# A change to a kernel

A Trainium2 kernel in raw Bass. Each change is traced through the code before it is run; then its result is given, and at the end why.

## The inputs

The reference program's inputs, by name, type and shape:

~~~text
x: float32 [2, 512, 512]
ctx_2048: float32 [2, 1024, 512]
mask_BxS2_bk0: bool [2, 1024]
L0_attn_wq: float32 [512, 2048]
L0_attn_wk: float32 [512, 512]
L0_attn_wv: float32 [512, 128]
L0_attn_wo: float32 [512, 512]
L0_ffn_Wg: float32 [2, 512, 8]
L0_ffn_bg: float32 [2, 8]
L0_ffn_Wup: float32 [6, 512, 256]
L0_ffn_bup: float32 [6, 256]
L0_ffn_Wsw: float32 [6, 256, 256]
L0_ffn_bsw: float32 [6, 256]
L0_ffn_Wdn: float32 [6, 256, 512]
L0_ffn_bdn: float32 [6, 512]
L0_ffn_Wsu: float32 [512, 512]
L0_ffn_bsu: float32 [512]
L0_ffn_Wsa: float32 [256, 256]
L0_ffn_bsa: float32 [256]
L0_ffn_Wsd: float32 [512, 512]
L0_ffn_bsd: float32 [512]
L1_attn_W_Q: float32 [16, 512, 128]
L1_attn_W_K: float32 [16, 512, 128]
L1_attn_W_V: float32 [16, 512, 128]
L1_attn_W_O: float32 [16, 128, 512]
L1_attn_b_Q: float32 [16, 128]
L1_attn_b_K: float32 [16, 128]
L1_attn_b_V: float32 [16, 128]
L1_attn_b_O: float32 [512]
L1_ffn_W1: float32 [7, 512, 512]
L1_ffn_Wg: float32 [7, 512, 512]
L1_ffn_W2: float32 [7, 512, 512]
L1_ffn_Ws1: float32 [512, 512]
L1_ffn_Wsg: float32 [512, 512]
L1_ffn_Ws2: float32 [512, 512]
L1_ffn_gate_w: float32 [512, 7]
L1_ffn_gate_b: float32 [7]
L1_ffn_biases: float32 [7]
~~~

## The kernel

This version passes the check below. Parts that the changes do not touch are left out, as marked.

~~~python
from contextlib import ExitStack
import numpy as np
import concourse.bass as bass
from concourse import mybir
ALU = mybir.AluOpType
ACT = mybir.ActivationFunctionType
AX = mybir.AxisListType
F32 = mybir.dt.float32
F16 = mybir.dt.float16
F32R = mybir.dt.float32r
BF16 = mybir.dt.bfloat16
U8 = mybir.dt.uint8
I32 = mybir.dt.int32
U32 = mybir.dt.uint32
P = 128
B, S, D = 2, 512, 512
NT = B * S // P
KD = D // P
QT = S // P
S2 = 1024
CT = S2 // P
H = 16
DQK = 128
KVH = 4
REP = H // KVH
DV = D // H
# ... lines 27 to 29 left out
SLOTS = 5
# ... lines 31 to 33 left out
XS = 2.0 ** 5
WS = 2.0 ** 8
PS_ = 2.0 ** 10
# ... lines 37 to 39 left out
def need(engine, sem, value):
    if isinstance(value, int) and value <= 0:
        return
    engine.wait_ge(sem, value)
# ... lines 44 to 60 left out
        self.ident = self.sb(ctx, "ident", [P, P], F32)
        self.identb = self.sb(ctx, "identb", [P, P], BF16)
        self.eps = self.sb(ctx, "eps", [P, 1], F32)
        self.PS = ctx.enter_context(nc.psum_tensor("PS", [P, 8, 512], F32))
# ... lines 65 to 71 left out
    def sb(self, ctx, name, shape, dt):
        self.n += 1
        return ctx.enter_context(self.nc.sbuf_tensor(f"{name}_{self.n}", shape, dt))
# ... lines 75 to 91 left out
    def place(self, names, at=0):
# ... lines 93 to 99 left out
class Norm:
# ... lines 101 to 104 left out
        self.XTh, self.XTl, self.scale = to or (c.XTh, c.XTl, XS)
# ... lines 106 to 137 left out
    def normalize(self, act, t):
        act.wait_ge(self.shift_done, t + 1)
        self.c.nc.scalar.activation(self.X[:, t, :], self.X[:, t, :], ACT.Identity, bias=self.shift[:, t:t + 1],
                                    scale=self.rstd[:, t:t + 1]).then_inc(self.normed, 1)
    def bank(self, t):
        return self.c.PS[:, self.banks[t % len(self.banks)], :]
    def turn(self, pe, t):
# ... lines 145 to 149 left out
        for k in range(KD):
            cols = slice(k * P, (k + 1) * P)
# ... lines 152 to 241 left out
class Gate:
    BANK = 5
# ... lines 244 to 246 left out
        self.XTh, self.XTl, _ = c.wide
# ... lines 248 to 261 left out
        self.exp_done = c.sem(ctx, "gate_exp")
# ... lines 263 to 322 left out
        sb = lambda name, shape, dt=F32: c.sb(ctx, name, shape, dt)
# ... lines 324 to 326 left out
        self.before32, self.before, self.ones = sb("before32", [P, P + NT + 1]), sb("before", [P, P], BF16), sb("ones", [P, P], BF16)
# ... lines 328 to 346 left out
class Router:
    BANK = 5
# ... lines 349 to 357 left out
        self.small, self.before, self.ones = of.small, of.before, of.ones
        n = self.Q
        sb = lambda name, shape, dt=F32: c.sb(ctx, name, shape, dt)
# ... lines 361 to 366 left out
        self.slot, self.order = sb("slot", [P, NT, n]), sb("order", [P, NT, n])
# ... lines 368 to 375 left out
        self.ft, self.first, self.eq7, self.bt = take([n, 8]), take([n, n]), take([n, n]), take([n, n])
# ... lines 377 to 393 left out
        self.step, self.shifted, self.exp_done = sem("route_step"), sem("shifted"), sem("gate_exp")
# ... lines 395 to 415 left out
    def counts(self, pe):
        c, n = self.c, self.Q
        bank = c.PS[:, self.BANK, :]
# ... lines 419 to 446 left out
    def copy(self, act, b):
        act.wait_ge(self.products_done, b + 1)
        self.c.nc.scalar.activation(self.gT[:, b, :], self.c.PS[0:self.Q, 6 + b, :], ACT.Copy,
                                    scale=1.0 / (XS * WS)).then_inc(self.copied, 1)
# ... lines 451 to 486 left out
    def place(self, dve, between):
        v, n = self.c.nc.vector, self.Q
        link = lambda i: self.link(dve, i)
        bank = self.c.PS[:, self.BANK, :]
# ... lines 491 to 543 left out
    def name(self, dve):
        v, bank = self.c.nc.vector, self.c.PS[:, self.BANK, :]
# ... lines 546 to 583 left out
def phase_ffn1(c, W, gate, **end):
# ... lines 585 to 588 left out
    with ExitStack() as ctx:
        sb = lambda name, shape, dt=F32: c.sb(ctx, name, shape, dt)
# ... lines 591 to 673 left out
        def _(pe):
# ... lines 675 to 750 left out
            for j in range(TILES):
                slot = pe.value_load(route.ring[0:1, j:j + 1], min_val=0, max_val=SLOTS - 1)
# ... lines 753 to 770 left out
        def _(act):
            def split_hi(n):
                slot, i = split_at(n)
# ... lines 774 to 785 left out
            def x_high(j):
                act.wait_ge(x_turned, j + 1)
                need(act, up2_done, KD + j - 1)
                nc.scalar.activation(th[:, j % 2], c.PS[:, XTU, :].rearrange("p (k q) -> p k q", k=KD), ACT.Copy,
                                     scale=XS).then_inc(x_hi, 1)
# ... lines 791 to 798 left out
            def put(j):
                act.wait_ge(down_done, j + 1)
                need(act, summed, 16 * (j - 1))
                nc.scalar.activation(yo[:, j % 2, :], c.PS[:, 4 + j % 2, :], ACT.Copy,
                                     scale=route.by_slot[:, j:j + 1]).then_inc(out_done, 1)
# ... lines 804 to 837 left out
        def _(dve):
            def split_lo(n):
                slot, i = split_at(n)
# ... lines 841 to 952 left out
def phase_ffn0(c, W, weights, gates, Y, front, **end):
    nc = c.nc
    XTh, XTl, _ = c.wide
# ... lines 956 to 959 left out
    N = ROUNDS * NE
    BR = 72
    with ExitStack() as ctx:
# ... lines 963 to 998 left out
        def at(buffer, m):
# ... lines 1000 to 1051 left out
        def _(pe):
# ... lines 1053 to 1058 left out
            def up(n, q, ms):
                pe.wait_ge(w_lo, CH * n + LAST[0])
                for m in ms:
                    b, mt = divmod(m, M0)
# ... lines 1063 to 1069 left out
            def second(n, q):
                pe.wait_ge(w_lo, CH * n + LAST[1])
                for m in range(UP):
                    b, mt = divmod(m, M0)
# ... lines 1074 to 1085 left out
            def down(n, q, b=None):
                final = isinstance(n, int) and n % NE == NE - 1
# ... lines 1088 to 1226 left out
        def _(dve):
# ... lines 1228 to 1253 left out
            def add(n, e, t, dst):
                first = isinstance(e, int) and e == 0
# ... lines 1256 to 1316 left out
class Attn1Front:
# ... lines 1318 to 1326 left out
        self.Vh, self.Vl, self.q32, self.Pr = weights.place([
            ("Vh", [P, NT, self.W], F16), ("Vl", [P, NT, self.W], F16), ("q32", [P, 2, 2, S], F32), ("Pr", [P, QT, S], F32)])
# ... lines 1329 to 1335 left out
    def load(self, sp, g, i):
        for h in range(self.GH):
            cols = slice(h * DQK, (h + 1) * DQK)
# ... lines 1339 to 1356 left out
    def weight_lo(self, dve, g, i):
        dve.wait_ge(self.w_hi, 4 * g + i + 1)
        flat = lambda a: a[:].rearrange("p k n -> p (k n)")
        self.c.nc.vector.scalar_tensor_tensor(out=flat(self.low[i]), in0=flat(self.stage[i]), scalar=WS, in1=flat(self.high[i]),
                                              op0=ALU.mult, op1=ALU.subtract).then_inc(self.w_lo, 1)
# ... lines 1362 to 1367 left out
    def v_high(self, act, g, t, bank):
        act.wait_ge(self.v_done, NT * g + t + 1)
        self.c.nc.scalar.activation(self.Vh[:, t, :], self.c.PS[:, bank, :], ACT.Copy, scale=1.0 / WS).then_inc(self.v_hi, 1)
    def v_low(self, dve, g, t, bank):
        dve.wait_ge(self.v_hi, NT * g + t + 1)
        self.c.nc.vector.scalar_tensor_tensor(out=self.Vl[:, t, :], in0=self.c.PS[:, bank, :], scalar=1.0 / WS,
                                              in1=self.Vh[:, t, :], op0=ALU.mult, op1=ALU.subtract).then_inc(self.v_lo, 1)
class Cross1Front:
    GS = 4
    R = 3 * DV
    MS = 32.0
    def __init__(self, c, ctx):
# ... lines 1380 to 1383 left out
        KS, QS, Vh, Vl, self.tri, self.triT = Region(c, c.nc.sbuf_usable_end // 32 * 32 - size, size).place(names)
        self.KS, self.QS, self.Vh, self.Vl = [KS], [QS], [Vh], [Vl]
        sem = lambda name: ctx.enter_context(c.nc.semaphore(f"cross1_{name}"))
        self.stack_in = [sem(f"stack{g}_in") for g in range(B * H // self.GS)]
        self.values_in = [sem(f"values{b}_in") for b in range(B)]
    def load_keys(self, sp, g):
        b, h4 = divmod(g, H // self.GS)
        for n, part in enumerate((0, 1, 0)):
            src = self.c.ctxT[part][b].rearrange("(k f p) s -> f p k s", f=4, p=DV)[h4]
            sp.dma_start(self.KS[g][n * DV:(n + 1) * DV], src).then_inc(self.stack_in[g], 16)
        sp.dma_start(self.KS[g][self.R:self.R + 2].rearrange("p h s -> p (h s)").bitcast(F32),
                     self.c.inp["c_shift"]).then_inc(self.stack_in[g], 16)
    def load_queries(self, sp, g):
        b, h4 = divmod(g, H // self.GS)
        rows = slice(h4 * DV, (h4 + 1) * DV)
        for n, part in enumerate((self.c.XTh, self.c.XTh, self.c.XTl)):
            sp.dma_start(self.QS[g][n * DV:(n + 1) * DV], part[rows, :, b * S:(b + 1) * S]).then_inc(self.stack_in[g], 16)
# ... lines 1401 to 1403 left out
def phase_attn1(c, front, cross, **end):
# ... lines 1405 to 1409 left out
    SC = 1.0 / float(np.sqrt(DQK)) / (XS * XS)
    with ExitStack() as ctx:
        sb = lambda name, shape, dt: c.sb(ctx, name, shape, dt)
# ... lines 1413 to 1417 left out
        Vh, Vl, q32, Pr = front.Vh, front.Vl, front.q32, front.Pr
# ... lines 1419 to 1423 left out
        PTh = sb("PTh", [P, 2, KD, S], F16)
        PTl = sb("PTl", [P, 2, KD, S], F16)
# ... lines 1426 to 1435 left out
        exp_done, inv_done, norm_done = sem("exp_done"), sem("inv_done"), sem("norm_done")
        t_done, pt_hi, pt_lo = sem("t_done"), sem("pt_hi"), sem("pt_lo")
        z_done, z_act, z_lo = sem("z_done"), sem("z_act"), sem("z_lo")
# ... lines 1439 to 1457 left out
        def _(pool):
            def z_part(g, u, uu):
# ... lines 1460 to 1462 left out
                nc.gpsimd.tensor_tensor(Zl[:, hh, to], z32[:, uu % 2, :], Zh[:, hh, to], ALU.subtract).then_inc(z_lo, 1)
# ... lines 1464 to 1473 left out
        def _(pe):
# ... lines 1475 to 1506 left out
            def values(u, uu):
# ... lines 1508 to 1516 left out
                last.then_inc(z_done, 1)
            def output(g, t):
# ... lines 1519 to 1532 left out
                if isinstance(g, int) and g == NG - 1 and t >= 3:
                    if t == 3:
                        pe.wait_ge(exp_done, QT * U * NG)
# ... lines 1536 to 1544 left out
            def body(g):
                first = isinstance(g, int) and g == 0
# ... lines 1547 to 1592 left out
        def _(act):
            def head_bias(i, g, hh):
                return bq[:, i, GH * g + hh:GH * g + hh + 1] if isinstance(g, int) else bq[:, i, bass.ds(GH * g + hh, 1)]
            def qk(g, u, uu, j):
# ... lines 1597 to 1601 left out
                nc.scalar.activation(q32[:, q, j, :], c.PS[:, j, :], ACT.Identity, bias=head_bias(j, g, hh),
                                     scale=1.0 / WS).then_inc(qk_act, 1)
                nc.scalar.activation(Qh[:, q, j, :], c.PS[:, j, :], ACT.Identity, bias=head_bias(j, g, hh),
                                     scale=1.0 / WS).then_inc(qk_act, 1)
            def z_out(g, u, uu):
                hh, b = divmod(uu, B)
                act.wait_ge(z_done, u + 1)
# ... lines 1609 to 1612 left out
                nc.scalar.activation(z32[:, uu % 2, :], c.PS[:, 6 + uu % 2, :], ACT.Identity,
                                     bias=head_bias(2, g, hh), scale=1.0 / PS_).then_inc(z_act, 1)
                nc.scalar.activation(Zh[:, hh, b * S:(b + 1) * S], c.PS[:, 6 + uu % 2, :], ACT.Identity,
                                     bias=head_bias(2, g, hh), scale=1.0 / PS_).then_inc(z_act, 1)
# ... lines 1617 to 1620 left out
            def exp(u, uu, qt):
# ... lines 1622 to 1627 left out
                nc.scalar.activation(Pr[:, qt, 0:w], c.PS[:, 2 + qt % 2, 0:w], ACT.Exp, bias=nbias[:, i:i + 1],
                                     scale=SC, accum_out=rsum[:, i:i + 1]).then_inc(exp_done, 1)
            def turned(u, uu, qt):
# ... lines 1631 to 1633 left out
                nc.scalar.activation(PTh[:, uu % 2, 0:qt + 1, qt * P:(qt + 1) * P],
                                     c.PS[:, 4 + qt % 2, 0:(qt + 1) * P].rearrange("p (k q) -> p k q", q=P),
                                     ACT.Copy, scale=PS_).then_inc(pt_hi, 1)
            def body(g):
                first = isinstance(g, int) and g == 0
# ... lines 1639 to 1670 left out
        def _(dve):
            def qk_lo_part(u, uu, j):
                q = uu % 2
                dve.wait_ge(qk_act, 4 * u + 2 * j + 2)
                nc.vector.tensor_tensor(Ql[:, q, j, :], q32[:, q, j, :], Qh[:, q, j, :], ALU.subtract).then_inc(qk_lo, 1)
# ... lines 1676 to 1692 left out
            def inverse(u, uu, qt):
                i = (uu % 2) * QT + qt
                dve.wait_ge(exp_done, QT * u + qt + 1)
# ... lines 1696 to 1704 left out
            def maximum(u, uu, qt):
# ... lines 1706 to 1710 left out
                nc.vector.tensor_scalar(nbias[:, i:i + 1], nmax[:, i:i + 1], SC, None, ALU.mult).then_inc(bias_done, 1)
            def turned(u, uu, qt):
                dve.wait_ge(pt_hi, QT * u + qt + 1)
                part = (slice(None), uu % 2, slice(0, qt + 1), slice(qt * P, (qt + 1) * P))
                nc.vector.scalar_tensor_tensor(
                    out=PTl[part], in0=c.PS[:, 4 + qt % 2, 0:(qt + 1) * P].rearrange("p (k q) -> p k q", q=P),
                    scalar=PS_, in1=PTh[part], op0=ALU.mult, op1=ALU.subtract).then_inc(pt_lo, 1)
            def body(g, more):
                first = isinstance(g, int) and g == 0
# ... lines 1720 to 1761 left out
            nc.vector.tensor_copy(cross.triT[:], front.triT32[:]).then_inc(const_done, 1)
# ... lines 1763 to 1770 left out
def phase_attn0(c, **end):
    nc = c.nc
    U = REP * B
    N = KVH * U
    SC = 1.0 / float(np.sqrt(DQK)) / (XS * XS)
    NS = 3
    HALF = DQK // 2
    VW = DV + 1
    FAR = 3.0e38
    TURNS = [(0, 1), (2,), (3,)]
# ... lines 1781 to 1783 left out
    Z_BANK = 6
    def turn_columns(j):
        first = SO0[TURNS[j][0]]
        return first, first + sum(SP0[qt] for qt in TURNS[j])
    def tiles(u):
        if not 0 <= u < N:
            return []
        first = u + u // REP + (1 if u % REP else 0)
# ... lines 1792 to 1796 left out
    with ExitStack() as ctx:
        sb = lambda name, shape, dt: c.sb(ctx, name, shape, dt)
# ... lines 1799 to 1809 left out
        Vh, Vl = sb("Vh", [P, NT, KVH, VW], F16), sb("Vl", [P, NT, KVH, VW], F16)
# ... lines 1811 to 1814 left out
        PTh, PTl = sb("PTh", [P, 2, sum(SP0)], F16), sb("PTl", [P, 2, sum(SP0)], F16)
# ... lines 1816 to 1825 left out
        s_done, max_done, exp_done = sem("s_done"), sem("max_done"), sem("exp_done")
        t_done, pt_hi, pt_lo = sem("t_done"), sem("pt_hi"), sem("pt_lo")
        z_done, inv_done, z_out = sem("z_done"), sem("inv_done"), sem("z_out")
# ... lines 1829 to 1833 left out
        z_bank = c.PS[:, Z_BANK, 0:QT * VW].rearrange("p (q e) -> p q e", q=QT)
# ... lines 1835 to 1854 left out
        def _(pool):
# ... lines 1856 to 1863 left out
            def low(n):
                g, b, hh = tile(n)
                u = KVH * B * g + REP * b + hh - 1
                hi, lo = (Kh[:, b, :], Kl[:, b, :]) if hh == 0 else (Qh[:, u % 2, :], Ql[:, u % 2, :])
                pool.wait_ge(r_hi, n + 1)
                nc.gpsimd.tensor_tensor(lo, r32[:, n % 2, :], hi, ALU.subtract).then_inc(r_lo, 1)
            nc.gpsimd.memset(zero[:], 0.0).then_inc(zeroed, 1)
            nc.gpsimd.memset(Vh[:, :, :, DV:VW], XS).then_inc(ones_done, 1)
            nc.gpsimd.memset(Vl[:, :, :, DV:VW], 0.0).then_inc(ones_done, 1)
# ... lines 1873 to 1879 left out
        def _(pe):
# ... lines 1881 to 1890 left out
            def scores(u, qt):
# ... lines 1892 to 1895 left out
                bank = score_bank(u, qt)
# ... lines 1897 to 1902 left out
            def turn(u, j):
                pe.wait_ge(exp_done, QT * u + TURNS[j][-1] + 1)
                need(pe, pt_lo, NTU * u + j - 1)
                first, _ = turn_columns(j)
# ... lines 1907 to 1912 left out
            def values(u):
# ... lines 1914 to 1922 left out
                last.then_inc(z_done, 1)
            def turn_z(t):
                if t == 0:
                    pe.wait_ge(z_out, N - REP)
                    pe.wait_ge(max_done, QT * N)
                if t == QT:
                    pe.wait_ge(z_out, N)
# ... lines 1930 to 1978 left out
        def _(act):
            def halves(n):
                act.wait_ge(a_cos, n + 1)
                need(act, r_sum, n - 1)
                for to, of in ((slice(0, HALF), slice(HALF, DQK)), (slice(HALF, DQK), slice(0, HALF))):
                    nc.scalar.activation(t2[to, n % 2, :], c.PS[of, n % 2, :], ACT.Copy, scale=1.0 / WS).then_inc(a_half, 1)
# ... lines 1985 to 1990 left out
            def exp(u, qt):
# ... lines 1992 to 1994 left out
                nc.scalar.activation(Pr[:, u % 2, qt, 0:w], Pr[:, u % 2, qt, 0:w], ACT.Exp, bias=nbias[:, i:i + 1],
                                     scale=-1.0).then_inc(exp_done, 1)
            def turned(u, j):
# ... lines 1998 to 2000 left out
                first, last = turn_columns(j)
                nc.scalar.activation(PTh[:, u % 2, first:last], c.PS[:, 4 + (NTU * u + j) % 2, 0:last - first],
                                     ACT.Copy, scale=PS_).then_inc(pt_hi, 1)
            act.wait_ge(ones_done, 2)
            for t in range(NT):
                act.wait_ge(v_done, t + 1)
                nc.scalar.activation(Vh[:, t, :, 0:DV], c.PS[:, 4 + t % 4, 0:KVH * DV].rearrange("p (g e) -> p g e", g=KVH),
                                     ACT.Copy, scale=1.0 / WS).then_inc(v_hi, 1)
# ... lines 2009 to 2024 left out
            for t in range(NT):
                act.wait_ge(zt_done, t + 1)
                nc.scalar.activation(ZTh[:, :, t * P:(t + 1) * P], c.PS[:, 2 + t % 2, :].rearrange("p (k q) -> p k q", k=KD),
                                     ACT.Copy, scale=XS).then_inc(zt_hi, 1)
# ... lines 2029 to 2033 left out
        def _(dve):
            def weights(g, hh):
# ... lines 2036 to 2040 left out
                nc.vector.scalar_tensor_tensor(out=wl[:, g, hh], in0=src, scalar=WS, in1=wh[:, g, hh],
                                               op0=ALU.mult, op1=ALU.subtract).then_inc(w_lo, 1)
# ... lines 2043 to 2055 left out
            def turned(u, j):
                dve.wait_ge(pt_hi, NTU * u + j + 1)
                first, last = turn_columns(j)
                nc.vector.scalar_tensor_tensor(
                    out=PTl[:, u % 2, first:last], in0=c.PS[:, 4 + (NTU * u + j) % 2, 0:last - first], scalar=PS_,
                    in1=PTh[:, u % 2, first:last], op0=ALU.mult, op1=ALU.subtract).then_inc(pt_lo, 1)
            def outputs(u):
                g, b, hh = u // U, u // REP % B, u % REP
                dve.wait_ge(z_done, u + 1)
                nc.vector.reciprocal(rinv[:, u % 2, :].unsqueeze(2), z_bank[:, :, DV:VW]).then_inc(inv_done, 1)
                dve.wait_ge(inv_done, u + 1)
                first = (REP * g + hh) * DV
                nc.vector.tensor_tensor(Z[:, b * QT:(b + 1) * QT, first:first + DV], z_bank[:, :, 0:DV],
                                        rinv[:, u % 2, :].unsqueeze(2).broadcast_to([P, QT, DV]), ALU.mult).then_inc(z_out, 1)
            def output_weights():
# ... lines 2071 to 2073 left out
                nc.vector.scalar_tensor_tensor(out=wol[:], in0=wo32[:], scalar=WS, in1=woh[:],
                                               op0=ALU.mult, op1=ALU.subtract).then_inc(wo_lo, 1)
            def z_part(t):
                part = (slice(None), slice(None), slice(t * P, (t + 1) * P))
                dve.wait_ge(zt_hi, t + 1)
                nc.vector.scalar_tensor_tensor(out=ZTl[part], in0=c.PS[:, 2 + t % 2, :].rearrange("p (k q) -> p k q", k=KD),
                                               scalar=XS, in1=ZTh[part], op0=ALU.mult, op1=ALU.subtract).then_inc(zt_lo, 1)
# ... lines 2081 to 2083 left out
            nc.vector.scalar_tensor_tensor(out=wvl[:], in0=wv32[:], scalar=WS, in1=wvh[:],
                                           op0=ALU.mult, op1=ALU.subtract).then_inc(wv_lo, 1)
            weights(0, 0)
            dve.wait_ge(ones_done, 2)
            for t in range(NT):
                dve.wait_ge(v_hi, t + 1)
                nc.vector.scalar_tensor_tensor(out=Vl[:, t, :, 0:DV],
                                               in0=c.PS[:, 4 + t % 4, 0:KVH * DV].rearrange("p (g e) -> p g e", g=KVH),
                                               scalar=1.0 / WS, in1=Vh[:, t, :, 0:DV], op0=ALU.mult,
                                               op1=ALU.subtract).then_inc(v_lo, 1)
# ... lines 2094 to 2129 left out
def phase_cross0(c, weights, **end):
    nc = c.nc
    SC = 1.0 / float(np.sqrt(D)) / (XS * XS)
    NC = B * CT
    with ExitStack() as ctx:
        sb = lambda name, shape, dt: c.sb(ctx, name, shape, dt)
# ... lines 2136 to 2143 left out
        Vh = sb("Vh", [P, NC, H, DV + 1], F16)
        Pr = sb("Pr", [P, 2, S2], F32)
        PTh, PTl = sb("PTh", [P, 2, S2], F16), sb("PTl", [P, 2, S2], F16)
# ... lines 2147 to 2154 left out
        exp_done, inv_done, val_done = sem("exp_done"), sem("inv_done"), sem("val_done")
        t_done, pt_hi, pt_lo = sem("t_done"), sem("pt_hi"), sem("pt_lo")
        z_done, added = sem("z_done"), sem("added")
        norm = Norm(c, ctx, lambda t: (added, t + 1), (0, 1, 2, 3), **end)
        block = ctx.enter_context(nc.Block())
        def slot(i):
# ... lines 2161 to 2165 left out
        def _(sp):
# ... lines 2167 to 2171 left out
            for b in range(B):
                sp.wait_ge(ct_lo, CT * (b + 1))
# ... lines 2174 to 2178 left out
            for b in range(B):
                for part, made in zip(c.values, (Vh[:].rearrange("p t h e -> p t (h e)"), Cl[:])):
                    sp.dma_start(part[b].rearrange("(t p) n -> p t n", p=P), made[:, b * CT:(b + 1) * CT, :]).then_inc(stored, 16)
# ... lines 2182 to 2184 left out
        def _(pool):
            nc.gpsimd.memset(Vh[:, :, :, DV:], XS).then_inc(values_made, 1)
            for t in range(NC):
                pool.wait_ge(c_hi, t + 1)
                nc.gpsimd.tensor_copy(Vh[:, t, :, 0:DV], Ch[:, t, :].rearrange("p (h e) -> p h e", h=H)).then_inc(values_made, 1)
            weights.split_lo(pool, 0, 0)
        @block.tensor
        def _(pe):
# ... lines 2193 to 2199 left out
            def scores(t):
                b = t // QT
                pe.wait_ge(ct_lo, CT * (b + 1))
                need(pe, exp_done, t - 1)
                tok = slice(t * P, (t + 1) * P)
                for half in range(2):
                    bank = c.PS[:, 2 * (t % 2) + half, :]
                    keys = slice(half * 512, half * 512 + 512)
                    pe.matmul(bank, ones[:], mrow[:, b, keys], start=True, stop=False, skip_group_check=True)
                    for k in range(KD):
                        last = products(pe, bank, (c.XTh[:, k, tok], c.XTl[:, k, tok]),
                                        (CTh[:, k, b, keys], CTl[:, k, b, keys]), start=False, stop=(k == KD - 1))
                last.then_inc(s_done, 1)
            def turn(t):
                pe.wait_ge(exp_done, t + 1)
                need(pe, pt_lo, t)
                pe.wait_ge(ct_lo, CT + 2 if t < 2 else NC)
                for k in range(CT):
                    last = pe.transpose(c.PS[:, 4 + k // 4, (k % 4) * P:(k % 4 + 1) * P], Pr[:, t % 2, k * P:(k + 1) * P],
                                        c.ident[:])
                last.then_inc(t_done, 1)
            def values(t):
                pe.wait_ge(pt_lo, t + 1)
                pe.wait_ge(c_lo, CT * (t // QT + 1))
                need(pe, added, t - 1)
                if t == 0:
                    pe.wait_ge(ct_lo, CT + 6)
                for k in range(CT):
                    at = (t // QT) * CT + k
                    last = products(pe, c.PS[:, 6 + t % 2, :], (PTh[:, t % 2, k * P:(k + 1) * P], PTl[:, t % 2, k * P:(k + 1) * P]),
                                    (Ch[:, at, :], Cl[:, at, :]), start=(k == 0), stop=(k == CT - 1))
                last.then_inc(z_done, 1)
            for t in range(CT):
# ... lines 2233 to 2235 left out
            for u in (*slot(0), *slot(1)):
                turn_context(u)
            for t in range(NT):
# ... lines 2239 to 2243 left out
                for u in slot(t + 2):
# ... lines 2245 to 2252 left out
        def _(act):
            def context_high(t):
                act.wait_ge(ct_done, t + 1)
                nc.scalar.activation(CTh[:, :, t // CT, (t % CT) * P:(t % CT + 1) * P],
                                     context_bank(t).rearrange("p (k q) -> p k q", k=KD),
                                     ACT.Copy, scale=XS).then_inc(ct_hi, 1)
                nc.scalar.activation(Ch[:, t, :], C32[:, t, :], ACT.Copy, scale=XS).then_inc(c_hi, 1)
            for t in (*range(CT), *slot(0), *slot(1)):
                context_high(t)
            for t in range(NT):
# ... lines 2263 to 2265 left out
                nc.scalar.activation(Pr[:, q, :], c.PS[:, 2 * q:2 * q + 2, :].rearrange("p a b -> p (a b)"), ACT.Exp,
                                     bias=nbias[:, q:q + 1], scale=SC, accum_out=rsum[:, q:q + 1]).then_inc(exp_done, 1)
                act.wait_ge(t_done, t + 1)
                need(act, z_done, t - 1)
                nc.scalar.activation(PTh[:, q, :], c.PS[:, 4:6, :].rearrange("p a b -> p (a b)"), ACT.Copy,
                                     scale=PS_).then_inc(pt_hi, 1)
                for u in slot(t + 2):
# ... lines 2273 to 2281 left out
        def _(dve):
            def context_low(t):
                dve.wait_ge(ct_hi, t + 1)
                to = (slice(None), slice(None), t // CT, slice((t % CT) * P, (t % CT + 1) * P))
                nc.vector.scalar_tensor_tensor(out=CTl[to], in0=context_bank(t).rearrange("p (k q) -> p k q", k=KD),
                                               scalar=XS, in1=CTh[to], op0=ALU.mult, op1=ALU.subtract).then_inc(ct_lo, 1)
                dve.wait_ge(c_hi, t + 1)
                nc.vector.scalar_tensor_tensor(out=Cl[:, t, :], in0=C32[:, t, :], scalar=XS, in1=Ch[:, t, :],
                                               op0=ALU.mult, op1=ALU.subtract).then_inc(c_lo, 1)
            for t in range(CT):
                context_low(t)
            dve.wait_ge(m_in, 16)
            nc.vector.tensor_scalar(mrow[:], m8[0:1], 1.0, -NEG, ALU.subtract, ALU.mult).then_inc(m_done, 1)
            nc.vector.memset(ones[:], 1.0).then_inc(m_done, 1)
            for t in slot(0):
                context_low(t)
            def maximum(t):
# ... lines 2299 to 2303 left out
                nc.vector.tensor_scalar(nbias[:, q:q + 1], nmax[:, q:q + 1], SC, None, ALU.mult).then_inc(bias_done, 1)
            def output(t):
                dve.wait_ge(z_done, t + 1)
# ... lines 2307 to 2309 left out
            for t in slot(1):
                context_low(t)
            for t in range(NT):
# ... lines 2313 to 2315 left out
                dve.wait_ge(exp_done, t + 1)
                nc.vector.reciprocal(rinv[:, q:q + 1], rsum[:, q:q + 1]).then_inc(inv_done, 1)
                dve.wait_ge(pt_hi, t + 1)
                nc.vector.scalar_tensor_tensor(out=PTl[:, q, :], in0=c.PS[:, 4:6, :].rearrange("p a b -> p (a b)"),
                                               scalar=PS_, in1=PTh[:, q, :], op0=ALU.mult, op1=ALU.subtract).then_inc(pt_lo, 1)
# ... lines 2321 to 2323 left out
                if t == 0:
                    nc.vector.tensor_reduce(valid[:], m8, AX.X, ALU.max).then_inc(v_done, 1)
                    dve.wait_ge(v_done, 1)
                    nc.vector.tensor_scalar(valid[:], valid[:], 1.0 / (PS_ * XS), None, ALU.mult).then_inc(v_done, 1)
# ... lines 2328 to 2330 left out
                                        ALU.mult).then_inc(val_done, 1)
                dve.wait_ge(val_done, t + 1)
                for u in slot(t + 2):
                    context_low(u)
                if t == 5:
                    weights.split_hi(dve, 0, 0)
            for t in range(NT - 1):
                norm.factors(dve, t)
            output(NT - 1)
            norm.moments(dve, NT - 1)
            norm.factors(dve, NT - 1)
            for t in range(NT):
                norm.low(dve, t)
def phase_cross1(c, cross, **end):
    nc = c.nc
    SC = 1.0 / float(np.sqrt(DV)) / (XS * XS)
    OFF = S2 - S
    K0 = OFF // P
# ... lines 2349 to 2358 stand in the diff
        for g in range(1, N // GS):
            cross.KS.append(sb(f"KS{g}", [P, GS, S2], F16))
            cross.QS.append(sb(f"QS{g}", [P, GS, S], F16))
        for b in range(1, B):
# ... lines 2363 to 2373 stand in the diff
        m_turned, m_shift, m_hi, m_lo, m_in = sem("m_turned"), sem("m_shift"), sem("m_hi"), sem("m_lo"), sem("m_in")
        e_done, exp_done = sem("e_done"), sem("exp_done")
        lo_dve, lo_pool = sem("lo_dve"), sem("lo_pool")
        z_done = sem("z_done")
        inv_done, z_out, added = sem("inv_done"), sem("z_out"), sem("added")
        norm = Norm(c, ctx, lambda t: (added, H * (t // QT + 1)), (0, 1, 2, 3), **end)
        block = ctx.enter_context(nc.Block())
# ... lines 2381 to 2404 stand in the diff
                sp.wait_ge(m_lo, g + 1)
                sp.dma_start(QS[g][R:R + 1], mh[:]).then_inc(m_in, 16)
                sp.dma_start(QS[g][R + 1:R + 2], ml[:]).then_inc(m_in, 16)
            half = N // GS // B
            for g in range(1, half):
                cross.load_queries(sp, g)
                cross.load_keys(sp, g)
            shift_rows(0)
            for g in range(half, N // GS):
                cross.load_queries(sp, g)
                cross.load_keys(sp, g)
            cross.load_values(sp, 1)
            for g in range(1, N // GS):
                shift_rows(g)
            norm.store(sp)
        @block.gpsimd
        def _(pool):
            def add(n):
                b, h, _, _ = head(n)
                pool.wait_ge(z_out, n + 1)
                x = c.X[:, b * QT:(b + 1) * QT, h * DV:(h + 1) * DV]
# ... lines 2426 to 2433 stand in the diff
        def _(pe):
            def max_tile(n, qt):
                _, _, g, h = head(n)
                i = QT * n + qt
                if qt == 0 and h == 0:
                    pe.wait_ge(cross.stack_in[g], 16 * 7)
                need(pe, max_done, i - 1)
                w = OFF + (qt + 1) * P
                lhs = QS[g][0:R, h, qt * P:(qt + 1) * P]
                pe.matmul(c.PS[:, 2 * (i % 2), :], lhs, KS[g][0:R, h, 0:512], start=True, stop=True)
                pe.matmul(c.PS[:, 2 * (i % 2) + 1, 0:w - 512], lhs, KS[g][0:R, h, 512:w], start=True, stop=False,
                          skip_group_check=True)
                pe.matmul(c.PS[:, 2 * (i % 2) + 1, w - 512 - P:w - 512], c.identb[:], tri[:], start=False, stop=True,
# ... lines 2447 to 2484 stand in the diff
                for qt in range(QT):
                    max_tile(n, qt)
                if n == GS:
                    turn_maxima(0, 0)
            for n in range(N + 1):
                for kt in range(CT):
                    if n < N:
# ... lines 2492 to 2516 stand in the diff
                    norm.root(act, t)
                if t > 0:
                    norm.normalize(act, t - 1)
            for t in range(NT):
                norm.high(act, t)
        @block.vector
        def _(dve):
            def max_tile(n, qt):
                i = QT * n + qt
                w = OFF + (qt + 1) * P
                dve.wait_ge(s_done, i + 1)
                nc.vector.tensor_reduce(M[:, n // GS, n % GS, qt:qt + 1],
                                        c.PS[:, 2 * (i % 2):2 * (i % 2) + 2, :].rearrange("p a b -> p (a b)")[:, 0:w],
# ... lines 2530 to 2536 stand in the diff
                nc.vector.tensor_copy(mh[:], mt[:]).then_inc(m_hi, 1)
                dve.wait_ge(m_hi, g + 1)
                nc.vector.tensor_tensor(ml[:], mt[:], mh[:], ALU.subtract).then_inc(m_lo, 1)
            def output(n):
                dve.wait_ge(z_done, CT * (n + 1))
                need(dve, added, n - 1)
                nc.vector.reciprocal(rinv[:, n % 2].unsqueeze(2), z_bank(n)[:, :, DV:ZW]).then_inc(inv_done, 1)
                dve.wait_ge(inv_done, n + 1)
                nc.vector.tensor_tensor(z[:, n % 2], z_bank(n)[:, :, 0:DV], rinv[:, n % 2].unsqueeze(2).broadcast_to([P, QT, DV]),
                                        ALU.mult).then_inc(z_out, 1)
            for n in range(LEAD):
                for qt in range(QT):
                    max_tile(n, qt)
                if n == GS:
# ... lines 2551 to 2563 stand in the diff
                if n == N:
                    for t in range(QT):
                        norm.factors(dve, t)
            for t in range(QT, NT):
                norm.moments(dve, t)
                if t > QT:
                    norm.factors(dve, t - 1)
            norm.factors(dve, NT - 1)
            for t in range(NT):
                norm.low(dve, t)
def mixture_and_attention(c, W, cross):
    with ExitStack() as ctx:
        wide = c.region(ctx, "wide_or_projections", 8 * KD * B * S)
        c.wide = (*wide.place([(n, [P, KD, B * S], F32R) for n in ("XRh", "XRl")]), 1.0)
        weights = ExpertWeights(c, ctx)
        phase_cross0(c, weights, to=c.wide)
        sums = c.region(ctx, "sums_or_projections", 4 * NT * D)
        Y, = sums.place([("Y", [P, NT, D], F32)])
# ... lines 2582 to 2601 left out
def constants():
    i, j = np.arange(S)[:, None], np.arange(S)[None, :]
    seen = ((j <= i) & (j > i - WIN)) | ((j < FRONT) & (j <= i - WIN))
    window = np.where(seen, 0.0, NEG)
    causal = np.where(np.tril(np.ones((P, P))) > 0, 0.0, NEG)
    freq = 1.0 / 10000.0 ** (np.arange(0, DQK, 2).astype(np.float32) / DQK)
    angle = np.outer(np.arange(S, dtype=np.float32), freq).T
    out = {
        "c_ident": np.eye(P),
        "c_below": np.tril(np.ones((8, 8)), -1),
        "c_before": np.c_[np.triu(np.ones((P, P)), 1), np.arange(P)[:, None] + P * np.arange(NT + 1)],
        "c_small": np.r_[P * np.arange(8), np.arange(TILES), np.arange(7), np.zeros(3), np.arange(P)],
        "c_tri": causal,
        "c_triT": causal.T,
        "c_shift": np.full((2, Cross1Front.GS * S2), -Cross1Front.MS, np.float16).view(np.float32),
        "c_mask0": np.concatenate([window[q * P:(q + 1) * P, k * P:(k + 1) * P] for q in range(QT) for k in KT0[q]], 1),
        "c_cos": np.concatenate([np.cos(angle)] * 2),
        "c_sin": np.concatenate([-np.sin(angle), np.sin(angle)]),
    }
    return {k: np.ascontiguousarray(v, dtype=np.float32) for k, v in out.items()}
def laid_out(v):
    v = {k: np.asarray(a) for k, a in v.items()}
# ... lines 2624 to 2626 left out
    twice = lambda a: np.stack([a, a])
    halved = lambda a: np.concatenate([a[..., 0::2], a[..., 1::2]], -1)
    out = {
        "x": v["x"].reshape(B * S, D),
        "ctx": v["ctx_2048"],
        "mask": np.ascontiguousarray(v["mask_BxS2_bk0"]).view(np.int32),
# ... lines 2633 to 2638 left out
        "ffn0_Wup": np.concatenate([v["L0_ffn_Wup"], v["L0_ffn_Wsu"].reshape(D, 2, E0).transpose(1, 0, 2)]),
        "ffn0_Wsw": np.concatenate([v["L0_ffn_Wsw"], twice(v["L0_ffn_Wsa"])]),
        "ffn0_Wdn": np.concatenate([v["L0_ffn_Wdn"], v["L0_ffn_Wsd"].reshape(2, E0, D)]),
        "ffn0_bup": by_tile(np.concatenate([v["L0_ffn_bup"], v["L0_ffn_bsu"].reshape(2, E0)])),
        "ffn0_bsw": by_tile(np.concatenate([v["L0_ffn_bsw"], twice(v["L0_ffn_bsa"])])),
        "ffn0_bdn": np.concatenate([v["L0_ffn_bdn"], v["L0_ffn_bsd"][None], np.zeros((1, D), np.float32)]),
        "attn1_WQ": v["L1_attn_W_Q"], "attn1_WK": v["L1_attn_W_K"],
        "attn1_WV": v["L1_attn_W_V"], "attn1_WO": v["L1_attn_W_O"],
        "attn1_bT": np.stack([v["L1_attn_b_Q"].T, v["L1_attn_b_K"].T, v["L1_attn_b_V"].T], 1),
        "attn1_bO": v["L1_attn_b_O"],
        "gate1_w": v["L1_ffn_gate_w"], "gate1_b": v["L1_ffn_gate_b"], "gate1_sel": v["L1_ffn_biases"],
        "ffn1_W1": np.concatenate([v["L1_ffn_W1"], v["L1_ffn_Ws1"][None]]),
        "ffn1_Wg": np.concatenate([v["L1_ffn_Wg"], v["L1_ffn_Wsg"][None]]),
        "ffn1_W2": np.concatenate([v["L1_ffn_W2"], v["L1_ffn_Ws2"][None]]),
    }
    return {k: np.ascontiguousarray(a) for k, a in out.items()}
# ... lines 2655 to 2667 left out
~~~

## The check

Each version is built for the chip and then run in the instruction-level simulator with its race detector on. The run must end, and the outputs must be finite and agree with the reference within bounds. A version can fail by a data race, a semaphore race, a deadlock, NaN or inf, wrong values, a read of memory that it has not written, or a refusal by the build. The simulator fills memory that was never written with NaN and refuses most reads of bytes that still belong to an earlier tile.

## Change 1, to the kernel above

~~~diff
--- before.py
+++ after.py
@@ -2349,10 +2349,13 @@
     GS, R, MS = cross.GS, cross.R, cross.MS
     N = B * H
     LEAD = GS + 2
-    SLOTS = 6
-    RING = CT + 5
+    SLOTS = 3
     ZW = DV + 1
-    ON_POOL = (0, 2, 4, 6, 7)
+    CHUNKS = [[(0, 1), (2,), (3, 4), (5,), (6, 7)], [(0,), (1, 2), (3,), (4, 5), (6, 7)]]
+    NCH = len(CHUNKS[0])
+    ON_POOL = (0, 3, 4)
+    WIDTHS = [S - max(kt - K0, 0) * P for kt in range(CT)]
+    FIRST = [sum(WIDTHS[:kt]) for kt in range(CT)]
     with ExitStack() as ctx:
         sb = lambda name, shape, dt: c.sb(ctx, name, shape, dt)
         sem = lambda name: c.sem(ctx, name)
@@ -2363,11 +2366,11 @@
             cross.Vh.append(sb(f"Vh{b}", [P, CT, H, DV + 1], F16))
             cross.Vl.append(sb(f"Vl{b}", [P, CT, D], F16))
         KS, QS, Vh, Vl, tri, triT = cross.KS, cross.QS, cross.Vh, cross.Vl, cross.tri, cross.triT
-        P32 = sb("P32", [P, SLOTS, S], F32)
+        P32 = sb("P32", [P, SLOTS, 2 * S], F32)
         M = sb("M", [P, N // GS, GS, QT], F32)
         mt = sb("mt", [GS * QT, P], F32)
         mh, ml = sb("mh", [GS * QT, P], F16), sb("ml", [GS * QT, P], F16)
-        PTh, PTl = sb("PTh", [P, RING, S], F16), sb("PTl", [P, RING, S], F16)
+        PTh, PTl = sb("PTh", [P, 2, sum(WIDTHS)], F16), sb("PTl", [P, 2, sum(WIDTHS)], F16)
         rinv = sb("rinv", [P, 2, QT], F32)
         z = sb("z", [P, 2, QT, DV], F32)
         s_done, max_done = sem("s_done"), sem("max_done")
@@ -2381,24 +2384,35 @@
         def head(n):
             b, i = divmod(n, H)
             return b, i // GS + 4 * (i % GS), n // GS, i % GS
-        def wait_lo(engine, n, kt):
-            on_pool = kt in ON_POOL
-            mine = [k for k in range(CT) if (k in ON_POOL) == on_pool]
-            engine.wait_ge(lo_pool if on_pool else lo_dve, len(mine) * n + mine.index(kt) + 1)
+        def chunk_of(n, kt):
+            for j, kts in enumerate(CHUNKS[n % 2]):
+                if kt in kts:
+                    return NCH * n + j, kt == kts[0], kt == kts[-1]
+        def wait_lo(engine, i):
+            n, j = divmod(i, NCH)
+            if j in ON_POOL:
+                engine.wait_ge(lo_pool, len(ON_POOL) * n + ON_POOL.index(j) + 1)
+            else:
+                engine.wait_ge(lo_dve, (NCH - len(ON_POOL)) * n + j)
+        def columns(i):
+            n, j = divmod(i, NCH)
+            kts = CHUNKS[n % 2][j]
+            return slice(FIRST[kts[0]], FIRST[kts[-1]] + WIDTHS[kts[-1]])
+        def chunk_banks(i):
+            return c.PS[:, 4:6, :].rearrange("p a b -> p (a b)") if i % 2 == 0 else c.PS[:, 6, :]
         def first_query(kt):
             return max(kt - K0, 0) * P
         def z_bank(n):
-            return c.PS[:, 6 + n % 2, 0:QT * ZW].rearrange("p (q e) -> p q e", q=QT)
-        def turned_bank(n):
-            return c.PS[0:GS * QT, 6 + n % 2, QT * ZW:QT * ZW + P]
+            return c.PS[:, 7, n % 2 * QT * ZW:(n % 2 + 1) * QT * ZW].rearrange("p (q e) -> p q e", q=QT)
+        turned_bank = c.PS[0:GS * QT, 7, 2 * QT * ZW:2 * QT * ZW + P]
         def turn_group(n):
             m = n + LEAD - 1
             return m // GS if m % GS == GS - 1 and GS <= m < N else None
-        def low_part(engine, ops, n, kt, done):
-            cols = slice(first_query(kt), S)
-            engine.wait_ge(exp_done, CT * n + kt + 1)
-            ops.tensor_tensor(PTl[:, (CT * n + kt) % RING, cols], P32[:, (CT * n + kt) % SLOTS, cols], PTh[:, (CT * n + kt) % RING, cols],
-                                 ALU.subtract).then_inc(done, 1)
+        def low_part(engine, ops, i, done):
+            cols = columns(i)
+            engine.wait_ge(exp_done, i + 1)
+            ops.tensor_tensor(PTl[:, i // NCH % 2, cols], P32[:, i % SLOTS, 0:cols.stop - cols.start],
+                              PTh[:, i // NCH % 2, cols], ALU.subtract).then_inc(done, 1)
         @block.sync
         def _(sp):
             def shift_rows(g):
@@ -2426,8 +2440,8 @@
                 nc.gpsimd.tensor_tensor(x, x, z[:, n % 2], ALU.add).then_inc(added, 1)
             for n in range(N + 2):
                 if n < N:
-                    for kt in ON_POOL:
-                        low_part(pool, nc.gpsimd, n, kt, lo_pool)
+                    for j in ON_POOL:
+                        low_part(pool, nc.gpsimd, NCH * n + j, lo_pool)
                 if n >= 2:
                     add(n - 2)
         @block.tensor
@@ -2447,38 +2461,43 @@
                           skip_group_check=True).then_inc(s_done, 1)
             def turn_maxima(g, n):
                 pe.wait_ge(max_done, QT * GS * (g + 1))
-                need(pe, z_out, n - 1)
-                pe.transpose(turned_bank(n), M[:, g].rearrange("p j q -> p (j q)"), c.ident[:]).then_inc(m_turned, 1)
+                need(pe, m_shift, g)
+                pe.transpose(turned_bank, M[:, g].rearrange("p j q -> p (j q)"), c.ident[:]).then_inc(m_turned, 1)
             def exp_tile(n, kt):
                 _, _, g, h = head(n)
-                i = CT * n + kt
+                i, first, final = chunk_of(n, kt)
                 if kt == 0 and n % GS == 0:
                     pe.wait_ge(m_in, 32 * (n // GS + 1))
-                need(pe, exp_done, i - 1)
+                if first:
+                    need(pe, exp_done, i - 1)
                 q0 = first_query(kt)
-                bank = c.PS[:, 4 + i % 2, :]
-                last = pe.matmul(bank[:, q0:S], KS[g][0:R + 2, h, kt * P:(kt + 1) * P], QS[g][0:R + 2, h, q0:S],
+                at = FIRST[kt] - columns(i).start
+                out = chunk_banks(i)[:, at:at + WIDTHS[kt]]
+                last = pe.matmul(out, KS[g][0:R + 2, h, kt * P:(kt + 1) * P], QS[g][0:R + 2, h, q0:S],
                                  start=True, stop=(kt < K0), skip_group_check=True)
                 if kt >= K0:
-                    last = pe.matmul(bank[:, q0:q0 + P], c.identb[:], triT[:], start=False, stop=True,
+                    last = pe.matmul(out[:, 0:P], c.identb[:], triT[:], start=False, stop=True,
                                      skip_group_check=True)
-                last.then_inc(e_done, 1)
+                if final:
+                    last.then_inc(e_done, 1)
             def value_tile(n, kt):
                 b, h, _, _ = head(n)
-                wait_lo(pe, n, kt)
+                i, first, _ = chunk_of(n, kt)
+                if first:
+                    wait_lo(pe, i)
                 if kt == 0:
                     if n % H == 0:
                         pe.wait_ge(cross.values_in[b], 32)
                     need(pe, z_out, n - 1)
-                    pe.wait_ge(m_shift, 1 + sum(turn_group(i) is not None for i in range(n + 1)))
-                hi, lo, slot = Vh[b][:, kt, h, :], Vl[b][:, kt, h * DV:(h + 1) * DV], (CT * n + kt) % RING
+                hi, lo = Vh[b][:, kt, h, :], Vl[b][:, kt, h * DV:(h + 1) * DV]
                 for qt in range(max(kt - K0, 0), QT):
-                    q = slice(qt * P, (qt + 1) * P)
-                    pe.matmul(z_bank(n)[:, qt, :], PTh[:, slot, q], hi, start=(kt == 0 and qt == 0), stop=False,
+                    at = FIRST[kt] + qt * P - first_query(kt)
+                    q = slice(at, at + P)
+                    pe.matmul(z_bank(n)[:, qt, :], PTh[:, n % 2, q], hi, start=(kt == 0 and qt == 0), stop=False,
                               skip_group_check=True)
-                    pe.matmul(z_bank(n)[:, qt, 0:DV], PTh[:, slot, q], lo, start=False, stop=False,
+                    pe.matmul(z_bank(n)[:, qt, 0:DV], PTh[:, n % 2, q], lo, start=False, stop=False,
                               skip_group_check=True)
-                    last = pe.matmul(z_bank(n)[:, qt, :], PTl[:, slot, q], hi, start=False,
+                    last = pe.matmul(z_bank(n)[:, qt, :], PTl[:, n % 2, q], hi, start=False,
                                      stop=(kt == qt + K0), skip_group_check=True)
                 last.then_inc(z_done, 1)
             for n in range(LEAD):
@@ -2492,25 +2511,26 @@
                         exp_tile(n, kt)
                     if kt % 2 == 1 and n + LEAD < N:
                         max_tile(n + LEAD, kt // 2)
+                    if kt == 0 and turn_group(n) is not None:
+                        turn_maxima(turn_group(n), n)
                     if n >= 1:
                         value_tile(n - 1, kt)
-                    if kt == 5 and turn_group(n) is not None:
-                        turn_maxima(turn_group(n), n)
             if not norm.to_dram:
                 for t in range(NT):
                     norm.turn(pe, t)
         @block.scalar
         def _(act):
             for n in range(N):
-                for kt in range(CT):
-                    i = CT * n + kt
-                    cols = slice(first_query(kt), S)
+                for j, kts in enumerate(CHUNKS[n % 2]):
+                    i = NCH * n + j
+                    cols = columns(i)
+                    width = cols.stop - cols.start
                     act.wait_ge(e_done, i + 1)
                     if i >= SLOTS:
-                        wait_lo(act, *divmod(i - SLOTS, CT))
-                    need(act, z_done, i + 1 - RING)
-                    nc.scalar.activation(P32[:, i % SLOTS, cols], c.PS[:, 4 + i % 2, cols], ACT.Exp, scale=SC)
-                    nc.scalar.activation(PTh[:, i % RING, cols], c.PS[:, 4 + i % 2, cols], ACT.Exp,
+                        wait_lo(act, i - SLOTS)
+                    need(act, z_done, CT * (n - 2) + kts[-1] + 1)
+                    nc.scalar.activation(P32[:, i % SLOTS, 0:width], chunk_banks(i)[:, 0:width], ACT.Exp, scale=SC)
+                    nc.scalar.activation(PTh[:, n % 2, cols], chunk_banks(i)[:, 0:width], ACT.Exp,
                                          scale=SC).then_inc(exp_done, 1)
             for t in range(NT + 1):
                 if t < NT:
@@ -2530,7 +2550,7 @@
                                         AX.X, ALU.max).then_inc(max_done, 1)
             def shift_parts(g, n):
                 dve.wait_ge(m_turned, g + 1)
-                nc.vector.tensor_scalar(mt[:], turned_bank(n), 1.0 / MS, -float(np.log(PS_)) / SC / MS,
+                nc.vector.tensor_scalar(mt[:], turned_bank, 1.0 / MS, -float(np.log(PS_)) / SC / MS,
                                         ALU.mult, ALU.add).then_inc(m_shift, 1)
                 dve.wait_ge(m_shift, g + 1)
                 need(dve, m_in, 32 * g)
@@ -2551,13 +2571,13 @@
                     shift_parts(0, 0)
             for n in range(N + 2):
                 for kt in range(CT):
-                    if n < N and kt not in ON_POOL:
-                        low_part(dve, nc.vector, n, kt, lo_dve)
+                    if n < N and kt in (3, 5):
+                        low_part(dve, nc.vector, NCH * n + kt // 2, lo_dve)
                     if kt % 2 == 1 and n + LEAD < N:
                         max_tile(n + LEAD, kt // 2)
-                    if kt == 2 and n >= 2:
+                    if kt == 0 and n >= 2:
                         output(n - 2)
-                    if kt == 6 and turn_group(n) is not None:
+                    if kt == 2 and turn_group(n) is not None:
                         shift_parts(turn_group(n), n)
                 if H + 4 <= n < H + 4 + QT:
                     norm.moments(dve, n - H - 4)
~~~

### Trace

1. Hunks, in order.
- Constants: `SLOTS` 6→3, `RING` removed; new `CHUNKS`, `NCH`=5, `ON_POOL`=(0,3,4) as chunk indices, `WIDTHS`, `FIRST`.
- Buffers: `P32` [P,3,1024] F32; `PTh`, `PTl` [P,2,sum(WIDTHS)] F16.
- Helpers: `chunk_of`, `wait_lo(i)`, `columns`, `chunk_banks` (banks 4–5 or 6); `z_bank` and `turned_bank` all in bank 7; `low_part` per chunk.
- Pool: `low_part` per chunk.
- PE: `turn_maxima` waits on `m_shift` instead of `z_out`; `exp_tile` and `value_tile` per chunk; the `m_shift` wait in `value_tile` removed.
- PE loop: `turn_maxima` moves from kt 5 to kt 0, ahead of `value_tile`.
- ACT: two Exp activations per chunk; new `z_done` count.
- DVE: `shift_parts` reads `turned_bank`.
- DVE loop: `low_part` at kt 3 and 5, `output` at kt 0, `shift_parts` at kt 2.

2. Numbers. CT=8, K0=4, QT=4, DV=32, ZW=33, N=32, GS=4, LEAD=6. WIDTHS=[512,512,512,512,512,384,256,128]. FIRST=[0,512,1024,1536,2048,2560,2944,3200], sum 3328. `P32` stays at 12 KiB. `PTh` and `PTl` go from 13·512·2=13312 bytes to 2·3328·2=13312 bytes each. SBUF does not grow.

3. Do the chunks fit their banks? With i=5n+j, an even i takes 1024 columns and an odd i takes 512.
- n=0, i=0..4: widths 1024, 512, 1024, 384, 384.
- n=1, i=5..9: widths 512 (odd), 1024 (even), 512 (odd), 896 (even), 384 (odd).
- Each matmul stays in one bank. Chunk (4,5) puts kt 4 at 0:512 and kt 5 at 512:896. Chunk (6,7) puts kt 6 at 0:256 and kt 7 at 256:384.
- kt 7's `start=True` clears that bank's bits after kt 6's `triT` add is already issued. Only bits go, and the data stays readable.
All indices are in bounds.

4. Semaphore counts.
- `wait_lo` for DVE chunks: j=1 gives 2n+1 and j=2 gives 2n+2. DVE issues `kt // 2` = 1, 2 at kt 3, 5, which matches.
- Pool order 0, 3, 4 gives 3n+1..3n+3, which matches.
- `e_done` fires once per chunk on `final`, and ACT waits i+1.
- `need(pe, exp_done, i - 1)` means chunk i−2, the last user of the same banks, has been read.
- `wait_lo(act, i - SLOTS)` frees `P32` slot i%3.
- `need(act, z_done, CT * (n - 2) + kts[-1] + 1)`: for n=2, chunk (0,1), the value is 2, so value tiles (0,0) and (0,1) have finished with those `PTh` columns. Heads n and n−2 share a chunking, so the columns coincide.
These close.

5. Bank 7 layout. `z_bank` for even n is columns 0:132, for odd n 132:264, and `turned_bank` is 264:392 on partitions 0:16. Before the change, heads alternated between banks 6 and 7.

6. Does DVE read bank 7 while PE writes it? `output(m)` waits `z_done` ≥ 8(m+1), then reads `z_bank(m)` in `reciprocal` and `tensor_tensor`, and increments `z_out` to m+1. PE's `value_tile(n, 0)` has `need(pe, z_out, n - 1)`, which means outputs 0..n−2 are done.
- n=1: `need` gets value 0 and returns with no wait. `value_tile(0, 7)` raises `z_done` to 8 at the end of PE trip 1. That releases `output(0)`, at DVE trip 2, kt 0, to read bank 7, columns 0:132, all 128 partitions.
- PE trip 2, kt 0 runs `exp_tile(2, 0)`, then `value_tile(1, 0)`, which writes bank 7, columns 132:264, all partitions.
- The other waits on PE's path are `exp_done` ≥ 9 and `wait_lo(pe, 5)` = `lo_pool` ≥ 4. Pool's `low_part` for chunk 5 depends only on `exp_done`. Chunk 8's exp waits on chunk 5's low part, and chunks before 10 need no `z_done`.
- None of these passes through `output(0)`. The first PE wait that does is `max_done` in `max_tile` at kt 1 or later, after `value_tile(1, 0)` has been issued.
- Middle trip, n=17: the wait is `z_out` ≥ 16, covering `output(15)`, while `output(16)` reads the other half unordered.
- Last trip, n=31: the wait is `z_out` ≥ 30, and `output(30)` is open in the same way.
The Trainium skill, "PSUM — Partial Sum Buffer", states that two engines on the same bank × quadrant collide even at disjoint columns, and that PSUM must be guarded by bank, not by address. With alternating banks, `z_out` ≥ n−1 covered the last reader of the same bank. With one bank it no longer does. Finding: an unordered PE write and DVE read of bank 7 on every head from n=1.

7. Is there an earlier conflict, in the prologue? `turn_maxima(0, 0)` writes bank 7, and `shift_parts(0, 0)` reads it after `m_turned` ≥ 1. The next bank-7 write is `value_tile(0, 0)`, whose `m_shift` wait is gone. `exp_tile(0, 0)` precedes it and waits `m_in` ≥ 32. SP issues those DMAs after `m_lo` ≥ 1, which follows `m_shift`. The chain orders them.

8. The transpose in the loop. `turn_group(n)`: m=n+5, and m%4=3 with 4≤m<32 gives n=2, 6, …, 26, so g=1..7.
- At n=2, `turn_maxima(1, 2)` waits `max_done` ≥ 32. Head 7's tiles are `max_tile(1 + 6, …)`, done in DVE trip 1, so the count is reachable.
- `need(pe, m_shift, 1)` guards the previous read of `turned_bank`.
- The transpose writes bank 7 while `output(0)` may be reading it, with the `z_out` wait removed.
- `shift_parts(1, 2)` reads bank 7 at DVE kt 2, while PE runs `value_tile(1, kt)` into bank 7 with no `m_shift` wait.
Both are further same-bank overlaps.

9. Do the written-bits survive? The transpose now stands after `value_tile(0, 7)` ends group 0 and before `value_tile(1, 0)`, whose first matmul has `start=True`. That start clears the bank's bits. qt 1..3 then find clear bits and overwrite. Head 0's finished data in the other half keeps its bytes. MATMULs complete in program order by the same PSUM page, so no open group loses its bits.

10. Deadlock? Trip 2 is followed on each engine.
- PE kt 0 needs `max_done` 32 from DVE trip 1, kt 7. That needs DVE's low parts for chunks 6 and 7, hence `e_done` from PE trip 1, kt 2 and 3, both already issued.
- DVE `output(0)` needs `z_done` 8 from PE trip 1.
- DVE kt 2 needs `m_turned` 2 from PE kt 0, and `m_in` 32, already met.
- PE `value_tile(n-1, kt)` needs low parts of head n−1, issued in Pool and DVE trip n−1.
- Pool `add(n-2)` needs `output(n-2)`, which needs `added` ≥ n−3 from Pool's earlier trip.
- ACT at head 2, chunk (0,1), needs `z_done` 2 from PE trip 1.
- PE `exp_tile(4, 0)` needs `m_in` 64, from `shift_parts(1, 2)` two trips earlier.
Every wait points backward, and no cycle appears.

11. Operands. Pool's `low_part` touches only `P32`, `PTh` and `PTl` in SBUF. ACT reads up to 1024 PSUM columns over banks 4–5, below the 4K PSUM free-dimension limit of the Trainium skill's "ScalarE: Activation LUTs". `P32[:, i % SLOTS, 0:width]` is written by ACT just ahead of the `PTh` activation that carries `exp_done`, and is read at the same width. All are legal.

12. Weighing. Space, indices, counts and accumulation bits hold, and no cycle forms. What remains is bank 7, shared by both z halves and the turned maxima, guarded by a wait that covers only the same-parity reader. The missing order is present on every schedule, and the same `z_done` = 8 point releases both sides. The first conflict is `output(0)` reading bank 7 against PE trip 2's transpose and `value_tile(1, 0)`. Forecast: a PSUM bank conflict, reported as a data race.

Verdict before the run: it fails with a data race (chance of passing: 14 in 100).

### Result

The version failed with a data race.

~~~text
PsumBankConflict: PSUM bank conflict (core 0): PE WRITE(PS) and the earlier DVE READ(PS) both use PSUM bank 7, partitions 0-31, and nothing orders them: the earlier instruction is DVE instruction #2032 and engine PE is only synchronized with DVE instructions through #2031.
Prior Instruction I-20491 : DVE Reciprocal wait:S[z_done_403]>=8 out=[dt.float32@rinv_390_set:[[8, 128], [1, 4]]] in=[dt.float32@PS_set+3616:[[4096, 128], [33, 4]]]  update:S[inv_done_404]++1
Current Instruction I-16001 :  PE Matmult wait:S[m_shift_395]>=1 out=[dt.float32@PS_set+3848:[[4096, 16], [1, 128]]] in=[dt.float32@ident_4_set:[[128, 128], [1, 128]], dt.float32@M_384_set+16:[[128, 128], [1, 16]]] start_tensor_calc=True stop_tensor_calc=True is_transpose=True tile_size=(128, 32) tile_position=(0, 0)  update:S[m_turned_394]++1
~~~

## Trying a fix

Steps 6 and 8 found it: the transpose at PS+3848 (bank 7, column 264) waits only `m_shift` ≥ 1, while `output(0)`'s Reciprocal reads PS+3616 (column 32). Bank 7's next writer must follow each DVE reader: `z_out` through the previous head, and `m_shift` before `value_tile`.

~~~diff
--- before.py
+++ after.py
@@ -2463,4 +2463,5 @@
                 pe.wait_ge(max_done, QT * GS * (g + 1))
                 need(pe, m_shift, g)
+                need(pe, z_out, n - 1)
                 pe.transpose(turned_bank, M[:, g].rearrange("p j q -> p (j q)"), c.ident[:]).then_inc(m_turned, 1)
             def exp_tile(n, kt):
@@ -2489,5 +2490,6 @@
                     if n % H == 0:
                         pe.wait_ge(cross.values_in[b], 32)
-                    need(pe, z_out, n - 1)
+                    need(pe, z_out, n)
+                    pe.wait_ge(m_shift, 1 + sum(turn_group(i) is not None for i in range(n + 2)))
                 hi, lo = Vh[b][:, kt, h, :], Vl[b][:, kt, h * DV:(h + 1) * DV]
                 for qt in range(max(kt - K0, 0), QT):
@@ -2578,5 +2580,5 @@
                     if kt == 0 and n >= 2:
                         output(n - 2)
-                    if kt == 2 and turn_group(n) is not None:
+                    if kt == 0 and turn_group(n) is not None:
                         shift_parts(turn_group(n), n)
                 if H + 4 <= n < H + 4 + QT:
~~~

Each bank 7 write now follows `output` of the previous head and the read of the turned maxima. The new risk is deadlock: with `shift_parts` left at kt 2, DVE would wait at kt 1 for a `max_tile` that PE issues after `value_tile(n - 1, 0)`. At kt 0, directly after `output(n - 2)`, the order is output, transpose, shift, values, without a cycle. The counts reach 32 and 8. A second hidden fault remains possible, but a pass is likely. Chance of passing: 88 in 100.

The patched version passed the check.

The run confirms the combined patch, which was not run on a chip; no hunk ran alone. It cures the fault by real order and keeps the chunks and the one shared bank. It gives up the overlap of `output(n - 1)` with `value_tile(n, 0)`. "waits only `m_shift` ≥ 1" is false: `turn_maxima` also waits `max_done` ≥ 32. `need(pe, m_shift, g)` is now redundant, because earlier value tiles wait for that count.

## Why change 1 failed

The Trainium skill, "PSUM — Partial Sum Buffer", decides the case: two engines collide on one bank × quadrant even at different columns. Before the change, `need(pe, z_out, n - 1)` in `turn_maxima` ordered the reported pair, and alternating banks in `z_bank` kept `value_tile(n, 0)` apart from `output(n - 1)`.

The fault would show on a chip when the accesses overlap: that page reports status 1004 and mostly wrong data for colliding reads.

The trace in hindsight. The forecast of a data race was right. Step 8 named the reported pair, and step 6 supplied the rule. Step 6 is false in "The other waits on PE's path are `exp_done` ≥ 9 and `wait_lo(pe, 5)`": `turn_maxima(1, 2)` stands between `exp_tile(2, 0)` and `value_tile(1, 0)` and adds `max_done` ≥ 32 and `m_shift` ≥ 1. Neither passes through `output(0)`, so the finding holds. Step 6 is also too broad in "With alternating banks, `z_out` ≥ n−1 covered the last reader of the same bank": for n=2, 6, …, 26 that last reader was `shift_parts`, and the removed `m_shift` wait in `value_tile` covered it. Step 12's "the same `z_done` = 8 point releases both sides" holds for DVE alone: PE waits on no `z_done` and reaches the transpose in program order. Step 12 left two writers of bank 7 as candidates; the failing run reports the transpose, which PE issues first. The overlaps with `value_tile` were not run as separate failures; the patched version orders them too.

To carry over. When alternating PSUM banks are folded into column ranges of one bank, recount the waits of every access to that bank, transposes included. Each must be ordered against every access by another engine to the same bank and 32-partition quadrant, not only against those to the same columns.
